# A change to a kernel

A Trainium2 kernel in raw Bass. Each change is traced through the code before it is run; then its result is given, and at the end why.

## The inputs

From the reference program:

~~~python
kernel_name = 'mk_hybrid_d1_jaxref_r4_1b2991'
~~~

The reference program's inputs, by name, type and shape:

~~~text
L0_attn_a_x: float32 [2, 1024, 1024]
L0_attn_a_w_attn: float32 [3072, 1024]
L0_attn_a_w_proj: float32 [1024, 1024]
L0_attn_a_adapter_wte: float32 [10, 1024]
L0_attn_a_gating: float32 [1]
L0_attn_b_Wqk_w: float32 [256, 1024]
L0_attn_b_Wqk_b: float32 [256]
L0_attn_b_Wv_w: float32 [128, 1024]
L0_attn_b_Wv_b: float32 [128]
L0_attn_b_Wo_w: float32 [1024, 128]
L0_attn_b_Wo_b: float32 [1024]
L0_ffn_W_base: float32 [1024, 1024]
L0_ffn_b_base: float32 [1024]
L0_ffn_W_router: float32 [8, 1024]
L0_ffn_b_router: float32 [8]
L0_ffn_lora_A: float32 [8, 1024, 16]
L0_ffn_lora_B: float32 [8, 16, 1024]
~~~

## The kernel

This version passes the check below. Parts that the changes do not touch are left out, as marked.

~~~python
from contextlib import ExitStack
import concourse.bass as bass
from concourse import mybir
F32 = mybir.dt.float32
F32R = mybir.dt.float32r
BF16 = mybir.dt.bfloat16
ALU = mybir.AluOpType
ACT = mybir.ActivationFunctionType
AX = mybir.AxisListType
P = 128
B = 2
T = 1024
C = 1024
TT = T // P
CC = C // P
HALF = 512
NH, HD = 32, 32
G = NH * HD // P
AK = 10
NE, R = 8, 16
NHB, HDB = 8, 16
GB = NHB // 4
EPS = 1e-5
MASKED = -1e30
SCALE_A = HD ** -0.5
SCALE_ADAPTER = C ** -0.5
SCALE_B_OUT = (NHB * HDB) ** -0.5
LAG = 3
RING = 4
AH = 3
PHASES = 11
PRODUCTS = ((0, 0), (0, 1), (1, 0))
class Heads:
    def __init__(self, causal):
        halves = [(t, h) for t in range(TT) for h in range(2)]
        if causal:
            self.main = [(t, max(t * P, h * HALF), (h + 1) * HALF) for t, h in halves if t * P < (h + 1) * HALF]
            self.max = [(t, h * HALF, min((h + 1) * HALF, (t + 1) * P), t if h == 0 else 4 + t)
                        for t, h in halves if h * HALF < (t + 1) * P]
        else:
            self.main = [(t, h * HALF, (h + 1) * HALF) for t, h in halves]
            self.max = [(t, h * HALF, (h + 1) * HALF, t + TT * h) for t, h in halves]
        self.causal = causal
        self.n = len(self.main)
        self.items = self.n + 1
        self.slots = 4 * self.n
        self.groups = G if causal else GB
        self.heads = 4 * self.groups
        self.pair = 1 if causal else 2
        self.lead = self.n + 6
        self.scale = SCALE_A if causal else 1.0
        self.last = [max(i for i, c in enumerate(self.main) if c[1] // HALF == h) for h in range(2)]
HA, HB = Heads(True), Heads(False)
def build_program(nc, x_in, w_qkv, w_proj, adapter, gating, rope_cos, rope_sin, w_base, b_base, w_lora_in,
                  b_router, w_lora_out, wb_qkv, bb_qkv, wb_out, bb_out, out):
    with ExitStack() as ctx:
# ... lines 57 to 68 left out
            def split(self, name, shape):
                return [self(f"{name}_{s}", shape, F32R) for s in ("hi", "lo")]
        def sem(name):
            return ctx.enter_context(nc.semaphore(name))
        def scratch(name, shape):
            return nc.dram_tensor(name, shape, F32, kind="Internal").ap()
        def raw(ap):
            return ap.bitcast(F32)
# ... lines 77 to 87 left out
        X = dense("X", [P, TT, C], F32)
# ... lines 89 to 103 left out
        at = early.split("at", [P, CC, AK])
# ... lines 105 to 120 left out
        att = Region(keep.at)
# ... lines 122 to 125 left out
        qst = att("qst", [98, 4, T], F32R)
        kst = att("kst", [98, 4, T], F32R)
        prob = att("prob", [P, 3, HALF], F32)
        phl = att.split("prob", [P, 2, HALF])
        vst = att("vst", [P, TT, 4, 96], F32R)
        src = [att.split(f"src{p}", [P, T]) for p in "qk"]
        turn = att("turn", [P, T], F32)
        rot = att("rot", [P, T], F32)
        vt = att("vt", [P, T], F32)
        y = att("y", [P, T], F32)
        den = att("den", [P, T], F32)
        rden = att("rden", [P, T], F32)
        y_tmp = att("y_tmp", [32, HALF], F32)
        ak_cur = att("ak_cur", [P, 2, 4 * AK], F32R)
        m_part = att("m_part", [P, 2, 16], F32)
# ... lines 141 to 146 left out
        banks = ctx.enter_context(nc.psum_tensor("banks", [P, 8, HALF], F32))
        AUX = banks[:, 0:2, :].rearrange("p b n -> p (b n)")
# ... lines 149 to 165 left out
        LN_DVE = 8
# ... lines 167 to 182 left out
        SA, SB = AttentionSems("a_"), AttentionSems("b_")
# ... lines 184 to 186 left out
        den_in, r_done, rd_out, rden_in = sem("den_in"), sem("r_done"), sem("rd_out"), sem("rden_in")
        y_mul, yt_out = sem("y_mul"), sem("yt_out")
# ... lines 189 to 201 left out
        SD, SO = DenseSems("d_", 4), DenseSems("o_", 1)
# ... lines 203 to 207 left out
        F_DVE = 14
        out_st = sem("out_st")
        def settle(eng):
            eng.sem_inc(passed, 1)
# ... lines 212 to 275 left out
        def pe_norm(pe, b, n):
            i = 4 * b + n
            for t in range(TT):
# ... lines 279 to 281 left out
                for c in range(CC):
                    last = pe.transpose(norm_bank(t)[:, c, :], xn[:, t % 2, c * P:(c + 1) * P], ident[:])
                last.then_inc(ln_tr, 1)
        def main_bank(k):
            return banks[:, 4 + k % 2, :]
        def max_bank(i):
            return banks[:, 2 + i % 2, :]
        def pe_max(pe, H, S, b, g, v, first=False, last=False):
            j, i = divmod(v, H.n)
            if last and v > H.slots:
                return
            if i == 0 and not (first and v == 0):
                n = H.items * (j - 1) + H.n
                pe.wait_ge(S.m_ready, H.heads * b + 4 * g + j)
                pe.wait_ge(S.max_used, H.items * (H.heads * b + 4 * g) + n - 1)
                pe.transpose(max_bank(n)[0:TT, 0:P], m_part[:, (j - 1) % 2, 0:TT], ident[:]).then_inc(S.max_ready, 1)
            if last and j >= 4:
                return
            n = H.items * j + i
            if i == 0:
                pe.wait_ge(S.stk_in[j % 4], 96 * (H.groups * b + g + j // 4 + 1))
            if not (first and n < 2):
                pe.wait_ge(S.max_used, H.items * (H.heads * b + 4 * g) + n - 1)
            qt, k0, k1, _ = H.max[i]
            diag = H.causal and k1 == (qt + 1) * P
# ... lines 307 to 312 left out
            mm.then_inc(S.max_ready, 1)
        def dve_max(dve, H, S, b, g, v, first=False, last=False):
            j, i = divmod(v, H.n)
            hb = H.heads * b + 4 * g
            if last and v > H.slots:
                return
            if i == 0 and not (first and v == 0):
                n, h = H.items * (j - 1) + H.n, j - 1
                dve.wait_ge(S.max_ready, H.items * hb + n + 1)
                if not (first and h < 2):
                    dve.wait_ge(S.aug_in[h % 2], 32 * (H.heads // 2 * b + 2 * g + h // 2))
                bank = max_bank(n)[0:TT, 0:P]
                dve.tensor_scalar(m_row[0][:, h % 2, :], bank, -1.0, None, ALU.mult).then_inc(S.mh_done, 1)
                dve.wait_ge(S.mh_done, hb + h + 1)
                dve.scalar_tensor_tensor(out=m_row[1][:, h % 2, :], in0=bank, scalar=-1.0,
                                         in1=raw(m_row[0][:, h % 2, :]), op0=ALU.mult,
                                         op1=ALU.subtract).then_inc(S.max_used, 1)
            if last and j >= 4:
                return
            n = H.items * j + i
            _, k0, k1, col = H.max[i]
            dve.wait_ge(S.max_ready, H.items * hb + n + 1)
            dve.tensor_reduce(m_part[:, j % 2, col:col + 1], max_bank(n)[:, 0:k1 - k0], AX.X,
                              ALU.max).then_inc(S.max_used, 1)
            if i == H.n - 1:
                lo, n2 = (4, 4) if H.causal else (0, TT)
                dve.wait_ge(S.max_used, H.items * hb + n + 1)
                dve.tensor_tensor(m_part[:, j % 2, lo:lo + n2], m_part[:, j % 2, lo:lo + n2],
                                  m_part[:, j % 2, 8:8 + n2], ALU.max).then_inc(S.m_ready, 1)
        def sp_max_rows(sp, H, S, b, g, h):
            sp.wait_ge(S.max_used, H.items * (H.heads * b + 4 * g + h + 1))
            settle(sp)
            for s in range(2):
                sp.dma_start(raw(qst[96 + s:97 + s, h % 4, :]), raw(m_row[s][:, h % 2, :])).then_inc(S.aug_in[h % 2], 16)
        def sp_stack(sp, H, S, b, g, h, first=False):
            width = HD if H.causal else HDB
            at_row = h * width if H.causal else (4 * g + h) * width
            rows = slice(at_row, at_row + width)
            if H.causal:
                sp.wait_ge(S.src_lo, 2 * H.groups * b + 2 * g + 2)
            else:
                sp.wait_ge(S.src_lo, 2 * b + 2)
            if not first:
                settle(sp)
                sp.wait_ge(S.pv_done, H.slots * (H.groups * b + g - 1) + H.n * (h + 1))
            settle(sp)
            for stack, part, order in ((qst, 0, (0, 1, 0)), (kst, 1, (0, 0, 1))):
                for i, s in enumerate(order):
                    sp.dma_start(raw(stack[32 * i:32 * i + width, h, :]),
                                 raw(src[part][s][rows, :])).then_inc(S.stk_in[h], 16)
        def pe_scores(pe, H, S, b, g, k, first=False):
            j, c = divmod(k, H.n)
            u = H.slots * (H.groups * b + g) + k
            if c == 0:
                pe.wait_ge(S.aug_in[j % 2], 32 * (H.heads // 2 * b + 2 * g + j // 2 + 1))
            if not (first and k < 2):
                pe.wait_ge(S.exp_done, u - 1)
            kt, q0, q1 = H.main[c]
            diag = H.causal and q0 == kt * P
            bank = main_bank(k)
            mm = pe.matmul(bank[:, 0:q1 - q0], kst[:, j % 4, kt * P:(kt + 1) * P], qst[:, j % 4, q0:q1],
                           start=True, stop=True)
            if diag:
                mm = pe.matmul(bank[:, 0:P], ident16[:], mask_main[:], start=False, stop=True, skip_group_check=True)
            mm.then_inc(S.st_ready, 1)
        def act_exp(act, H, S, b, g, k, ring, first=False):
            kt, q0, q1 = H.main[k % H.n]
            u = H.slots * (H.groups * b + g) + k
            act.wait_ge(S.st_ready, u + 1)
            if not (first and k < 3):
                act.wait_ge(S.lo_done, u - 2)
            act.activation(prob[:, (ring + k) % 3, 0:q1 - q0], main_bank(k)[:, 0:q1 - q0], ACT.Exp,
                           scale=H.scale).then_inc(S.exp_done, 1)
        def act_hi(act, H, S, b, g, k, ring, first=False):
            kt, q0, q1 = H.main[k % H.n]
            u = H.slots * (H.groups * b + g) + k
            act.wait_ge(S.exp_done, u + 1)
            if not (first and k < 2):
                act.wait_ge(S.pv_done, u - 1)
            act.copy(phl[0][:, k % 2, 0:q1 - q0], prob[:, (ring + k) % 3, 0:q1 - q0]).then_inc(S.hi_done, 1)
        def dve_lo(dve, H, S, b, g, k, ring):
            kt, q0, q1 = H.main[k % H.n]
            u = H.slots * (H.groups * b + g) + k
            dve.wait_ge(S.hi_done, u + 1)
            dve.tensor_tensor(phl[1][:, k % 2, 0:q1 - q0], prob[:, (ring + k) % 3, 0:q1 - q0],
                              raw(phl[0][:, k % 2, 0:q1 - q0]), ALU.subtract).then_inc(S.lo_done, 1)
        def pe_pv(pe, H, S, b, g, k, first=False):
            if k < 0:
                g, k = g - 1, k + H.slots
            j, c = divmod(k, H.n)
            kt, q0, q1 = H.main[c]
            half = q0 // HALF
            u = H.slots * (H.groups * b + g) + k
            pe.wait_ge(S.lo_done, u + 1)
            if H.causal:
                v_stat = vst[:, kt, j, :]
                if k == 0:
                    pe.wait_ge(S.v_lo, H.groups * b + g + 1)
            else:
                v_stat = vsb[:, kt, 4 * g + j, :]
            if kt == 0 and j % H.pair == 0 and not (first and j == 0):
                pe.wait_ge(S.y_done, 2 * ((H.heads * b + 4 * g + j) // H.pair if not H.causal else H.heads * b + 4 * g + j)
                           - 1 + half)
            for s in range(2):
                mm = pe.matmul(banks[0:96, 6 + half, q0 - half * HALF:q1 - half * HALF], v_stat,
                               phl[s][:, k % 2, 0:q1 - q0], start=(kt == 0 and s == 0 and j % H.pair == 0),
                               stop=True,
                               skip_group_check=True)
            mm.then_inc(S.pv_done, 1)
        def y_index(H, b, g, j, half):
            per = H.heads // H.pair
            return 2 * (per * b + 4 // H.pair * g + j // H.pair) + half
        def act_y(act, H, S, b, g, j, half, first=False):
            n = y_index(H, b, g, j, half)
            act.wait_ge(S.pv_done, H.slots * (H.groups * b + g) + H.n * j + H.last[half] + 1)
            if not (first and j // H.pair == 0 and half == 0):
                act.wait_ge(S.y_done, n)
            row = 32 * (j % 4) if H.causal else 32 * ((4 * g + j) // 2)
            act.copy(y_tmp[:], banks[32:64, 6 + half, :])
            act.copy(den[row:row + 32, half * HALF:(half + 1) * HALF], banks[64:96, 6 + half, :]).then_inc(S.y_tmp, 1)
        def dve_y(dve, H, S, b, g, j, half):
            n = y_index(H, b, g, j, half)
            dve.wait_ge(S.y_tmp, n + 1)
            row = 32 * (j % 4) if H.causal else 32 * ((4 * g + j) // 2)
            dve.tensor_tensor(y[row:row + 32, half * HALF:(half + 1) * HALF], banks[0:32, 6 + half, :], y_tmp[:],
                              ALU.add).then_inc(S.y_done, 1)
# ... lines 439 to 442 left out
                        yield (AUX[:, h * HALF:(h + 1) * HALF], wq[part][a][:, c, :],
                               xt[x][:, c, h * HALF:(h + 1) * HALF], c == 0 and (a, x) == (0, 0),
                               c == CC - 1 and (a, x) == PRODUCTS[-1])
        Q_SLOTS, K_SLOTS, V_SLOTS = range(2, 10), range(10, 18), range(20, 28)
        PER_SLOT = 6
        def pe_a_part(pe, b, g, p):
            pe.wait_ge(SA.w_lo, 3 * G * b + 3 * g + p + 1)
            if p == 0:
                pe.wait_ge(SA.v_lo, G * b + g)
            else:
                pe.wait_ge(SA.raw_in, 2 * G * b + 2 * g + p)
        def pe_a_adapter(pe, b, g):
            pe.wait_ge(ak_in, G * b + g + 1)
            pe.wait_ge(SA.src_lo, 2 * G * b + 2 * g + 1)
            pe.wait_ge(a_vt_in, G * b + g + 1)
            for h in range(2):
                for n, (a, x) in enumerate(PRODUCTS):
                    mm = pe.matmul(AUX[0:4 * AK, h * HALF:(h + 1) * HALF], ak_cur[:, a, :],
                                   src[0][x][:, h * HALF:(h + 1) * HALF], start=n == 0, stop=n == 2)
            mm.then_inc(asc_ready, 1)
        def dve_a_adapter_keys(dve, b, g, first=False):
            dve.wait_ge(asc_ready, G * b + g)
            dve.tensor_copy(ak_cur[:], raw(ak_all[:, g, :, :])).then_inc(ak_in, 1)
        def pe_a_values(pe, b, g):
            pe.wait_ge(asc_in, G * b + g + 1)
            for t in range(TT):
                mm = pe.transpose(AUX[:, t * P:(t + 1) * P], vt[:, t * P:(t + 1) * P], ident[:])
            mm.then_inc(SA.aux, 1)
        def turned_values():
            return AUX.rearrange("p (t j d) -> p t j d", t=TT, d=HD)
        def act_a_values(act, b, g):
            act.wait_ge(SA.aux, G * b + g + 1)
            act.wait_ge(SA.pv_done, HA.slots * (G * b + g))
            act.copy(vst[:, :, :, 0:HD], turned_values()).then_inc(SA.v_hi, 1)
        def dve_a_values(dve, b, g):
            dve.wait_ge(SA.v_hi, G * b + g + 1)
            dve.tensor_tensor(vst[:, :, :, HD:2 * HD], turned_values(), raw(vst[:, :, :, 0:HD]),
                              ALU.subtract).then_inc(SA.v_lo, 1)
        def act_a_copy_out(act, b, g, p):
            if p < 3:
                act.wait_ge(SA.proj_done, 3 * G * b + 3 * g + p + 1)
            else:
                act.wait_ge(asc_ready, G * b + g + 1)
            if p == 2:
                act.copy(vt[:], AUX).then_inc(a_vt_in, 1)
                return
            if p == 0:
                act.wait_ge(asc_out, 16 * (G * b + g))
# ... lines 491 to 497 left out
        def act_a_rope_hi(act, b, g, p):
            act.wait_ge(rope_done, 2 * G * b + 2 * g + p + 1)
            act.wait_ge(SA.stk_in[3], 96 * (G * b + g))
            act.copy(src[p][0][:], turn[:]).then_inc(SA.src_hi, 1)
        def dve_a_rope(dve, b, g, p):
            n = 2 * G * b + 2 * g + p
            dve.wait_ge(SA.raw_in, n + 1)
            dve.wait_ge(rope_done, n)
            settle(dve)
            dve.stream_shuffle(rot[:], turn[:], [(i + HD // 2) % HD for i in range(HD)]).then_inc(turned, 1)
            dve.wait_ge(turned, n + 1)
            dve.tensor_tensor(rot[:], rot[:], sin[:], ALU.mult).then_inc(sin_done, 1)
        def pool_a_rope(pool, b, g, p):
            n = 2 * G * b + 2 * g + p
            pool.wait_ge(turned, n + 1)
            pool.tensor_tensor(turn[:], turn[:], cos[:], ALU.mult).then_inc(cos_done, 1)
            pool.wait_ge(cos_done, n + 1)
            pool.wait_ge(sin_done, n + 1)
            pool.tensor_tensor(turn[:], turn[:], rot[:], ALU.add).then_inc(rope_done, 1)
            pool.wait_ge(SA.src_hi, n + 1)
            pool.tensor_tensor(src[p][1][:], turn[:], raw(src[p][0][:]), ALU.subtract).then_inc(SA.src_lo, 1)
        def sp_a_weights(sp, b, g, p):
            n = 3 * G * b + 3 * g + p
            sp.wait_ge(SA.w_lo, n)
            settle(sp)
            sp.dma_start(wq_raw[:], w_qkv[g, p]).then_inc(SA.w_in, 16)
        def pool_a_weights(pool, b, g, p, first=False):
# ... lines 525 to 547 left out
        def dve_a_result_reciprocals(dve, b, g):
            n = G * b + g
            dve.wait_ge(den_in, 16 * n + 16)
            dve.wait_ge(rd_out, 16 * n)
            dve.reciprocal(r_col[:], d_col[:]).then_inc(r_done, 1)
        def pool_a_result(pool, b, g):
            n = G * b + g
            pool.wait_ge(rden_in, 64 * n + 64)
            pool.tensor_tensor(rden[:], y[:], rden[:], ALU.mult).then_inc(y_mul, 1)
# ... lines 557 to 565 left out
        def pe_a_group(pe, b, g, first, more):
# ... lines 567 to 569 left out
            for k in range(HA.slots):
                if k + 1 < HA.slots or more:
                    pe_scores(pe, HA, SA, b, g, k + 1)
                if k == 0:
                    pe_a_values(pe, b, g)
                pe_max(pe, HA, SA, b, g, k + HA.lead, last=not more)
                for slots, p, products in parts:
                    if k not in slots:
                        continue
                    if k == slots[0]:
                        pe_a_part(pe, b, g + 1, p)
                    for _ in range(PER_SLOT):
                        o, a, x, start, stop = next(products)
                        mm = pe.matmul(o, a, x, start=start, stop=stop)
                    if k == slots[-1]:
                        mm.then_inc(SA.proj_done, 1)
                if k == 34 and more:
                    pe_a_adapter(pe, b, g + 1)
                if k > 0 or not first:
                    pe_pv(pe, HA, SA, b, g, k - 1, first)
        def act_a_group(act, b, g, first, more):
            for k in range(HA.slots):
                if k + 1 < HA.slots or more:
                    act_exp(act, HA, SA, b, g, k + 1, 0, first)
                act_hi(act, HA, SA, b, g, k, 0, first)
                if k == 0:
                    act_a_values(act, b, g)
                j, c = divmod(k, HA.n)
                if c == 10:
                    if j == 0 and not first:
                        act.wait_ge(den_in, 16 * (G * b + g))
                    act_y(act, HA, SA, b, g, j, 0, first)
                if c == 0 and k > 0:
                    act_y(act, HA, SA, b, g, j - 1, 1, first)
                if k == 0 and not first:
                    act_y(act, HA, SA, b, g - 1, 3, 1)
                if more:
                    for at_k, p in ((10, 0), (18, 1), (28, 2), (35, 3)):
                        if k == at_k:
                            act_a_copy_out(act, b, g + 1, p)
                    for at_k, p in ((15, 0), (23, 1)):
                        if k == at_k:
                            act_a_rope_hi(act, b, g + 1, p)
        def dve_a_group(dve, b, g, first, more):
            for k in range(HA.slots):
                dve_max(dve, HA, SA, b, g, k + HA.lead, last=not more)
                dve_lo(dve, HA, SA, b, g, k, 0)
                if k == 0:
                    dve_a_values(dve, b, g)
                j, c = divmod(k, HA.n)
                if c == 10:
                    if j == 0:
                        dve.wait_ge(y_mul, G * b + g)
                    dve_y(dve, HA, SA, b, g, j, 0)
                if c == 0 and k > 0:
                    dve_y(dve, HA, SA, b, g, j - 1, 1)
                if k == 0 and not first:
                    dve_y(dve, HA, SA, b, g - 1, 3, 1)
                if k == 3 and not first:
                    dve_a_result_reciprocals(dve, b, g - 1)
                if more:
                    if k in (11, 19):
                        dve_a_rope(dve, b, g + 1, 0 if k == 11 else 1)
                    if k == 30:
                        dve_a_adapter_keys(dve, b, g + 1)
        def pool_a_group(pool, b, g, first, more):
            if not first:
                pool_a_result(pool, b, g - 1)
            for p in range(3):
                if more and p < 2:
                    pool_a_rope(pool, b, g + 1, p)
                if more >= 2:
                    pool_a_weights(pool, b, g + 2, p)
        def sp_a_group(sp, b, g, first, more):
            for k in range(HA.slots):
                if k in (0, 15, 22) and more >= 2:
                    sp_a_weights(sp, b, g + 2, (0, 15, 22).index(k))
                if k == 1:
                    sp_stack(sp, HA, SA, b, g, 3, first)
                if k == 2 and not first:
                    sp_a_result_denominators(sp, b, g - 1)
                if k == 10 and not first:
                    sp_a_result_store(sp, b, g - 1)
                if k in (26, 27, 38) and more:
                    sp_stack(sp, HA, SA, b, g + 1, (26, 27, 38).index(k))
                if (k + 6) % HA.n == 0 and ((k + 6) // HA.n < 4 or more):
                    sp_max_rows(sp, HA, SA, b, g, (k + 6) // HA.n)
                if k == 36 and more:
                    sp_a_adapter_store(sp, b, g + 1)
        def groups(eng, b, body):
            body(eng, b, 0, True, G - 1)
            with eng.Fori(1, G - 2) as g:
                body(eng, b, g, False, 2)
            body(eng, b, G - 2, False, 1)
            body(eng, b, G - 1, False, 0)
# ... lines 665 to 693 left out
            pool_a_result(pool, b, G - 1)
        def pe_a(pe, b):
            for p in range(3):
                pe_a_part(pe, b, 0, p)
                for o, a, x, start, stop in pe_project(p):
                    mm = pe.matmul(o, a, x, start=start, stop=stop)
                mm.then_inc(SA.proj_done, 1)
            pe_a_adapter(pe, b, 0)
            pe.wait_ge(SA.fill, 2 * b + 2)
            for v in range(HA.lead):
                pe_max(pe, HA, SA, b, 0, v, first=True)
            pe_scores(pe, HA, SA, b, 0, 0, first=True)
            groups(pe, b, pe_a_group)
            pe_pv(pe, HA, SA, b, G, -1)
        def act_a(act, b):
            act_a_copy_out(act, b, 0, 0)
            act_a_rope_hi(act, b, 0, 0)
            act_a_copy_out(act, b, 0, 1)
            act_a_rope_hi(act, b, 0, 1)
            act_a_copy_out(act, b, 0, 2)
            act_a_copy_out(act, b, 0, 3)
            act_exp(act, HA, SA, b, 0, 0, 0, first=True)
            groups(act, b, act_a_group)
            act_y(act, HA, SA, b, G - 1, 3, 1)
        def dve_a(dve, b):
            dve.wait_ge(tab_in, 32 * b + 32)
            for p in range(2):
                dve_a_rope(dve, b, 0, p)
            dve_a_adapter_keys(dve, b, 0)
            for v in range(HA.lead):
                dve_max(dve, HA, SA, b, 0, v, first=True)
            groups(dve, b, dve_a_group)
            dve_y(dve, HA, SA, b, G - 1, 3, 1)
            dve_a_result_reciprocals(dve, b, G - 1)
        CH_ROWS = [min(3, G - 3 * c) * 4 * AK for c in range(AH)]
        def sp_adapter(sp, b):
# ... lines 730 to 1034 left out
        def sp_b(sp, b):
# ... lines 1036 to 1044 left out
            for g in range(GB):
                for k in range(HB.slots):
                    if g + 1 < GB and k in (18, 34, 50):
                        sp_stack(sp, HB, SB, b, g + 1, (18, 34, 50).index(k))
                    if g and k == 1:
                        sp_stack(sp, HB, SB, b, g, 3)
                    if (k + 6) % HB.n == 0 and ((k + 6) // HB.n < 4 or g + 1 < GB):
                        sp_max_rows(sp, HB, SB, b, g, (k + 6) // HB.n)
        def pool_b(pool, b):
            for i, (part, value) in enumerate(((qst[0:96, :, :], 0.0), (kst[0:96, :, :], 0.0), (kst[96:98, :, :], 1.0))):
                pool.memset(raw(part), value).then_inc(SB.fill, 1)
                pool.wait_ge(SB.fill, 8 * b + i + 1)
                settle(pool)
# ... lines 1058 to 1063 left out
        def pe_b(pe, b):
# ... lines 1065 to 1080 left out
            for g in range(GB):
                for k in range(HB.slots):
                    if k + 1 < HB.slots or g + 1 < GB:
                        pe_scores(pe, HB, SB, b, g, k + 1)
                    pe_max(pe, HB, SB, b, g, k + HB.lead, last=g == GB - 1)
                    if k or g:
                        pe_pv(pe, HB, SB, b, g, k - 1, g == 0)
            pe_pv(pe, HB, SB, b, GB, -1)
        def act_b(act, b):
            for p in range(3):
                act.wait_ge(SB.w_in, 16 * (3 * b + p) + 16)
# ... lines 1092 to 1107 left out
            for g in range(GB):
                ring = HB.slots * g % 3
                for k in range(HB.slots):
                    if k + 1 < HB.slots or g + 1 < GB:
                        act_exp(act, HB, SB, b, g, k + 1, ring, g == 0)
                    act_hi(act, HB, SB, b, g, k, ring, g == 0)
                    if k % (2 * HB.n) == 0 and (k or g):
                        for half in range(2):
                            act_y(act, HB, SB, b, *((g, k // HB.n - 1) if k else (g - 1, 3)), half, g == 0)
            for half in range(2):
                act_y(act, HB, SB, b, GB - 1, 3, half)
            act.wait_ge(by_y, b + 1)
            act.copy(xt[0][:, 0, :], y[:]).then_inc(by_hi, 1)
        def turned_b(odd):
            return AUX.rearrange("p (t j d) -> p t j d", t=TT, d=HDB)[:, :, odd::2, :]
        def dve_b(dve, b):
# ... lines 1124 to 1137 left out
            for g in range(GB):
                ring = HB.slots * g % 3
                for k in range(HB.slots):
                    dve_max(dve, HB, SB, b, g, k + HB.lead, last=g == GB - 1)
                    dve_lo(dve, HB, SB, b, g, k, ring)
                    if k % (2 * HB.n) == 0 and (k or g):
                        for half in range(2):
                            dve_y(dve, HB, SB, b, *((g, k // HB.n - 1) if k else (g - 1, 3)), half)
            for half in range(2):
                dve_y(dve, HB, SB, b, GB - 1, 3, half)
            dve.wait_ge(SB.y_done, NHB * (b + 1))
            dve.reciprocal(rden[:], den[:]).then_inc(by_r, 1)
            dve.wait_ge(by_r, b + 1)
            dve.scalar_tensor_tensor(out=y[:], in0=y[:], scalar=SCALE_B_OUT, in1=rden[:], op0=ALU.mult,
# ... lines 1152 to 1283 left out
def kernel(L0_attn_a_x, L0_attn_a_w_attn, L0_attn_a_w_proj, L0_attn_a_adapter_wte, L0_attn_a_gating,
# ... lines 1285 to 1293 left out
    halves = lambda w_: f32(w_).reshape(2, HALF, CC, P).transpose(0, 3, 2, 1)
# ... lines 1295 to 1301 left out
    arrays = {
# ... lines 1303 to 1307 left out
        "rope_cos": np.tile(np.concatenate([cos_t, cos_t]), (4, 1)),
        "rope_sin": np.tile(np.concatenate([-sin_t, sin_t]), (4, 1)),
# ... lines 1310 to 1321 left out
    for name, a in arrays.items():
        arrays[name] = np.ascontiguousarray(a)
        args[name] = nc.dram_tensor(name + "_dram", a.shape, F32, kind="ExternalInput").ap()
    args["out"] = nc.dram_tensor("out_dram", (B, T, C), F32, kind="ExternalOutput").ap()
# ... lines 1326 to 1329 left out
~~~

## The check

Each version is built for the chip and then run in the instruction-level simulator with its race detector on. The run must end, and the outputs must be finite and agree with the reference within bounds. A version can fail by a data race, a semaphore race, a deadlock, NaN or inf, wrong values, a read of memory that it has not written, or a refusal by the build. The simulator fills memory that was never written with NaN and refuses most reads of bytes that still belong to an earlier tile. The race detector takes semaphore waits and drains, with what follows from them, as order. Queue order serves between TensorE's matmuls and transposes, except in the row-tile case below; on another engine it does not order a compute instruction's write after an earlier compute instruction's read, whatever the distance. It also counts as data races, when nothing orders them, two engines on one PSUM bank and 32-partition quadrant, reads included; two matmuls from different row tiles of one tiling mode into one bank and quadrant; and two Pool instructions in which different Q7 cores both read or both write the same 16 partitions, the cores being counted from each operand's start partition. A wait on an engine's compute instruction covers its earlier compute instructions. Most reads of SBUF or PSUM bytes last written under another tensor's name are refused, padding included.

## Change 1, to the kernel above

~~~diff
--- before.py
+++ after.py
@@ -32,14 +32,16 @@
 PRODUCTS = ((0, 0), (0, 1), (1, 0))
 class Heads:
     def __init__(self, causal):
-        halves = [(t, h) for t in range(TT) for h in range(2)]
         if causal:
-            self.main = [(t, max(t * P, h * HALF), (h + 1) * HALF) for t, h in halves if t * P < (h + 1) * HALF]
-            self.max = [(t, h * HALF, min((h + 1) * HALF, (t + 1) * P), t if h == 0 else 4 + t)
-                        for t, h in halves if h * HALF < (t + 1) * P]
+            order = ((0, 1), (1, 1), (7, 1), (0, 0), (2, 1), (6, 1), (3, 1), (2, 0), (5, 1), (4, 1), (1, 0), (3, 0))
         else:
-            self.main = [(t, h * HALF, (h + 1) * HALF) for t, h in halves]
-            self.max = [(t, h * HALF, (h + 1) * HALF, t + TT * h) for t, h in halves]
+            order = ((0, 1), *((t + 1 - h, h) for t in range(TT - 1) for h in (1, 0)), (TT - 1, 0))
+        self.main = [(t, max(t * P, h * HALF) if causal else h * HALF, (h + 1) * HALF) for t, h in order]
+        if causal:
+            order = ((2, 0), (3, 0), (4, 0), (0, 0), (5, 0), (6, 0), (6, 1), (1, 0), (7, 0), (5, 1), (4, 1), (7, 1))
+            self.max = [(t, h * HALF, min((h + 1) * HALF, (t + 1) * P), t if h == 0 else 4 + t) for t, h in order]
+        else:
+            self.max = [(t, h * HALF, (h + 1) * HALF, t + TT * h) for t in range(TT) for h in range(2)]
         self.causal = causal
         self.n = len(self.main)
         self.items = self.n + 1
@@ -126,7 +128,7 @@
         qst = att("qst", [98, 4, T], F32R)
         kst = att("kst", [98, 4, T], F32R)
         prob = att("prob", [P, 3, HALF], F32)
-        phl = att.split("prob", [P, 2, HALF])
+        phl = att.split("prob", [P, 3, HALF])
         vst = att("vst", [P, TT, 4, 96], F32R)
         src = [att.split(f"src{p}", [P, T]) for p in "qk"]
         turn = att("turn", [P, T], F32)
@@ -134,7 +136,7 @@
         vt = att("vt", [P, T], F32)
         y = att("y", [P, T], F32)
         den = att("den", [P, T], F32)
-        rden = att("rden", [P, T], F32)
+        rden = vt
         y_tmp = att("y_tmp", [32, HALF], F32)
         ak_cur = att("ak_cur", [P, 2, 4 * AK], F32R)
         m_part = att("m_part", [P, 2, 16], F32)
@@ -284,20 +286,26 @@
                 last.then_inc(ln_tr, 1)
         def main_bank(k):
             return banks[:, 4 + k % 2, :]
+        def max_index(H, j, i, first):
+            if i == 0:
+                return 0 if first and j == 0 else H.items * j - 1
+            return H.items * j + i
+        def turn_index(H, j, last):
+            return H.items * j - (1 if last and j == 4 else 0)
         def max_bank(i):
             return banks[:, 2 + i % 2, :]
         def pe_max(pe, H, S, b, g, v, first=False, last=False):
             j, i = divmod(v, H.n)
-            if last and v > H.slots:
+            if last and v > H.slots + 1:
                 return
-            if i == 0 and not (first and v == 0):
-                n = H.items * (j - 1) + H.n
+            if i == 1 and not (first and v == 1):
+                n = turn_index(H, j, last)
                 pe.wait_ge(S.m_ready, H.heads * b + 4 * g + j)
                 pe.wait_ge(S.max_used, H.items * (H.heads * b + 4 * g) + n - 1)
                 pe.transpose(max_bank(n)[0:TT, 0:P], m_part[:, (j - 1) % 2, 0:TT], ident[:]).then_inc(S.max_ready, 1)
             if last and j >= 4:
                 return
-            n = H.items * j + i
+            n = max_index(H, j, i, first)
             if i == 0:
                 pe.wait_ge(S.stk_in[j % 4], 96 * (H.groups * b + g + j // 4 + 1))
             if not (first and n < 2):
@@ -313,11 +321,11 @@
             mm.then_inc(S.max_ready, 1)
         def dve_max(dve, H, S, b, g, v, first=False, last=False):
             j, i = divmod(v, H.n)
+            if last and v > H.slots + 1:
+                return
             hb = H.heads * b + 4 * g
-            if last and v > H.slots:
-                return
-            if i == 0 and not (first and v == 0):
-                n, h = H.items * (j - 1) + H.n, j - 1
+            if i == 1 and not (first and v == 1):
+                n, h = turn_index(H, j, last), j - 1
                 dve.wait_ge(S.max_ready, H.items * hb + n + 1)
                 if not (first and h < 2):
                     dve.wait_ge(S.aug_in[h % 2], 32 * (H.heads // 2 * b + 2 * g + h // 2))
@@ -329,7 +337,7 @@
                                          op1=ALU.subtract).then_inc(S.max_used, 1)
             if last and j >= 4:
                 return
-            n = H.items * j + i
+            n = max_index(H, j, i, first)
             _, k0, k1, col = H.max[i]
             dve.wait_ge(S.max_ready, H.items * hb + n + 1)
             dve.tensor_reduce(m_part[:, j % 2, col:col + 1], max_bank(n)[:, 0:k1 - k0], AX.X,
@@ -339,8 +347,8 @@
                 dve.wait_ge(S.max_used, H.items * hb + n + 1)
                 dve.tensor_tensor(m_part[:, j % 2, lo:lo + n2], m_part[:, j % 2, lo:lo + n2],
                                   m_part[:, j % 2, 8:8 + n2], ALU.max).then_inc(S.m_ready, 1)
-        def sp_max_rows(sp, H, S, b, g, h):
-            sp.wait_ge(S.max_used, H.items * (H.heads * b + 4 * g + h + 1))
+        def sp_max_rows(sp, H, S, b, g, h, last=False):
+            sp.wait_ge(S.max_used, H.items * (H.heads * b + 4 * g) + turn_index(H, h + 1, last) + 1)
             settle(sp)
             for s in range(2):
                 sp.dma_start(raw(qst[96 + s:97 + s, h % 4, :]), raw(m_row[s][:, h % 2, :])).then_inc(S.aug_in[h % 2], 16)
@@ -387,18 +395,18 @@
             kt, q0, q1 = H.main[k % H.n]
             u = H.slots * (H.groups * b + g) + k
             act.wait_ge(S.exp_done, u + 1)
-            if not (first and k < 2):
-                act.wait_ge(S.pv_done, u - 1)
-            act.copy(phl[0][:, k % 2, 0:q1 - q0], prob[:, (ring + k) % 3, 0:q1 - q0]).then_inc(S.hi_done, 1)
+            if not (first and k < 3):
+                act.wait_ge(S.pv_done, u - 2)
+            act.copy(phl[0][:, (ring + k) % 3, 0:q1 - q0], prob[:, (ring + k) % 3, 0:q1 - q0]).then_inc(S.hi_done, 1)
         def dve_lo(dve, H, S, b, g, k, ring):
             kt, q0, q1 = H.main[k % H.n]
             u = H.slots * (H.groups * b + g) + k
             dve.wait_ge(S.hi_done, u + 1)
-            dve.tensor_tensor(phl[1][:, k % 2, 0:q1 - q0], prob[:, (ring + k) % 3, 0:q1 - q0],
-                              raw(phl[0][:, k % 2, 0:q1 - q0]), ALU.subtract).then_inc(S.lo_done, 1)
-        def pe_pv(pe, H, S, b, g, k, first=False):
+            dve.tensor_tensor(phl[1][:, (ring + k) % 3, 0:q1 - q0], prob[:, (ring + k) % 3, 0:q1 - q0],
+                              raw(phl[0][:, (ring + k) % 3, 0:q1 - q0]), ALU.subtract).then_inc(S.lo_done, 1)
+        def pe_pv(pe, H, S, b, g, k, ring, first=False):
             if k < 0:
-                g, k = g - 1, k + H.slots
+                g, k, ring = g - 1, k + H.slots, ring - H.slots
             j, c = divmod(k, H.n)
             kt, q0, q1 = H.main[c]
             half = q0 // HALF
@@ -406,26 +414,25 @@
             pe.wait_ge(S.lo_done, u + 1)
             if H.causal:
                 v_stat = vst[:, kt, j, :]
-                if k == 0:
-                    pe.wait_ge(S.v_lo, H.groups * b + g + 1)
+                if c == 0 and j in (0, 3):
+                    pe.wait_ge(S.v_lo, 2 * (H.groups * b + g) + (1 if j == 0 else 2))
             else:
                 v_stat = vsb[:, kt, 4 * g + j, :]
             if kt == 0 and j % H.pair == 0 and not (first and j == 0):
-                pe.wait_ge(S.y_done, 2 * ((H.heads * b + 4 * g + j) // H.pair if not H.causal else H.heads * b + 4 * g + j)
-                           - 1 + half)
+                pe.wait_ge(S.y_done, y_index(H, b, g, j, half) - 1)
             for s in range(2):
                 mm = pe.matmul(banks[0:96, 6 + half, q0 - half * HALF:q1 - half * HALF], v_stat,
-                               phl[s][:, k % 2, 0:q1 - q0], start=(kt == 0 and s == 0 and j % H.pair == 0),
+                               phl[s][:, (ring + k) % 3, 0:q1 - q0], start=(kt == 0 and s == 0 and j % H.pair == 0),
                                stop=True,
                                skip_group_check=True)
             mm.then_inc(S.pv_done, 1)
         def y_index(H, b, g, j, half):
             per = H.heads // H.pair
-            return 2 * (per * b + 4 // H.pair * g + j // H.pair) + half
+            return 2 * (per * b + 4 // H.pair * g + j // H.pair) + 1 - half
         def act_y(act, H, S, b, g, j, half, first=False):
             n = y_index(H, b, g, j, half)
             act.wait_ge(S.pv_done, H.slots * (H.groups * b + g) + H.n * j + H.last[half] + 1)
-            if not (first and j // H.pair == 0 and half == 0):
+            if not (first and j // H.pair == 0 and half == 1):
                 act.wait_ge(S.y_done, n)
             row = 32 * (j % 4) if H.causal else 32 * ((4 * g + j) // 2)
             act.copy(y_tmp[:], banks[32:64, 6 + half, :])
@@ -443,12 +450,20 @@
                         yield (AUX[:, h * HALF:(h + 1) * HALF], wq[part][a][:, c, :],
                                xt[x][:, c, h * HALF:(h + 1) * HALF], c == 0 and (a, x) == (0, 0),
                                c == CC - 1 and (a, x) == PRODUCTS[-1])
-        Q_SLOTS, K_SLOTS, V_SLOTS = range(2, 10), range(10, 18), range(20, 28)
-        PER_SLOT = 6
-        def pe_a_part(pe, b, g, p):
+        Q_SLOTS, K_SLOTS, V_SLOTS = range(2, 10), range(11, 19), range(21, 29)
+        COPY_OUT = (10, 19, 29, 37)
+        ROPE_DVE, ROPE_HI = (12, 21), (15, 24)
+        ADAPTER, TURN_V = 36, 40
+        Y_CHUNK = ((1, 0), (0, 2))
+        RECIPROCALS = 5
+        WEIGHTS, STACKS = (0, 32, 37), (26, 27, 38, 1)
+        DENOMINATORS, STORE, ADAPTER_STORE = 4, 12, 39
+        PROJECTION = 6 * CC
+        def pe_a_part(pe, b, g, p, first=False):
             pe.wait_ge(SA.w_lo, 3 * G * b + 3 * g + p + 1)
             if p == 0:
-                pe.wait_ge(SA.v_lo, G * b + g)
+                if not first:
+                    pe.wait_ge(SA.v_lo, 2 * (G * b + g))
             else:
                 pe.wait_ge(SA.raw_in, 2 * G * b + 2 * g + p)
         def pe_a_adapter(pe, b, g):
@@ -468,22 +483,30 @@
             for t in range(TT):
                 mm = pe.transpose(AUX[:, t * P:(t + 1) * P], vt[:, t * P:(t + 1) * P], ident[:])
             mm.then_inc(SA.aux, 1)
-        def turned_values():
-            return AUX.rearrange("p (t j d) -> p t j d", t=TT, d=HD)
-        def act_a_values(act, b, g):
+        def turned_values(part):
+            heads = slice(0, 3) if part == 0 else slice(3, 4)
+            return heads, AUX.rearrange("p (t j d) -> p t j d", t=TT, d=HD)[:, :, heads, :]
+        def act_a_values(act, b, g, part, first=False):
             act.wait_ge(SA.aux, G * b + g + 1)
-            act.wait_ge(SA.pv_done, HA.slots * (G * b + g))
-            act.copy(vst[:, :, :, 0:HD], turned_values()).then_inc(SA.v_hi, 1)
-        def dve_a_values(dve, b, g):
-            dve.wait_ge(SA.v_hi, G * b + g + 1)
-            dve.tensor_tensor(vst[:, :, :, HD:2 * HD], turned_values(), raw(vst[:, :, :, 0:HD]),
+            if not first:
+                act.wait_ge(SA.pv_done, HA.slots * (G * b + g - 1) + HA.n * (3 + part))
+            if part:
+                act.wait_ge(SA.v_lo, 2 * (G * b + g) + 1)
+            heads, values = turned_values(part)
+            act.copy(vst[:, :, heads, 0:HD], values).then_inc(SA.v_hi, 1)
+        def dve_a_values(dve, b, g, part):
+            dve.wait_ge(SA.v_hi, 2 * (G * b + g) + part + 1)
+            heads, values = turned_values(part)
+            dve.tensor_tensor(vst[:, :, heads, HD:2 * HD], values, raw(vst[:, :, heads, 0:HD]),
                               ALU.subtract).then_inc(SA.v_lo, 1)
-        def act_a_copy_out(act, b, g, p):
+        def act_a_copy_out(act, b, g, p, first=False):
             if p < 3:
                 act.wait_ge(SA.proj_done, 3 * G * b + 3 * g + p + 1)
             else:
                 act.wait_ge(asc_ready, G * b + g + 1)
             if p == 2:
+                if not first:
+                    act.wait_ge(yt_out, 16 * (G * b + g - 1))
                 act.copy(vt[:], AUX).then_inc(a_vt_in, 1)
                 return
             if p == 0:
@@ -570,91 +593,95 @@
             for k in range(HA.slots):
                 if k + 1 < HA.slots or more:
                     pe_scores(pe, HA, SA, b, g, k + 1)
-                if k == 0:
-                    pe_a_values(pe, b, g)
                 pe_max(pe, HA, SA, b, g, k + HA.lead, last=not more)
                 for slots, p, products in parts:
                     if k not in slots:
                         continue
                     if k == slots[0]:
                         pe_a_part(pe, b, g + 1, p)
-                    for _ in range(PER_SLOT):
+                    at, n = slots.index(k), len(slots)
+                    for _ in range(PROJECTION * at // n, PROJECTION * (at + 1) // n):
                         o, a, x, start, stop = next(products)
                         mm = pe.matmul(o, a, x, start=start, stop=stop)
                     if k == slots[-1]:
                         mm.then_inc(SA.proj_done, 1)
-                if k == 34 and more:
+                if k == ADAPTER and more:
                     pe_a_adapter(pe, b, g + 1)
-                if k > 0 or not first:
-                    pe_pv(pe, HA, SA, b, g, k - 1, first)
+                if k == TURN_V and more:
+                    pe_a_values(pe, b, g + 1)
+                if k > 1 or not first:
+                    pe_pv(pe, HA, SA, b, g, k - 2, 0, first)
         def act_a_group(act, b, g, first, more):
             for k in range(HA.slots):
                 if k + 1 < HA.slots or more:
                     act_exp(act, HA, SA, b, g, k + 1, 0, first)
                 act_hi(act, HA, SA, b, g, k, 0, first)
-                if k == 0:
-                    act_a_values(act, b, g)
+                for at_k, p in zip(COPY_OUT, range(4)):
+                    if k == at_k and more:
+                        act_a_copy_out(act, b, g + 1, p, first)
                 j, c = divmod(k, HA.n)
-                if c == 10:
-                    if j == 0 and not first:
-                        act.wait_ge(den_in, 16 * (G * b + g))
-                    act_y(act, HA, SA, b, g, j, 0, first)
-                if c == 0 and k > 0:
-                    act_y(act, HA, SA, b, g, j - 1, 1, first)
-                if k == 0 and not first:
-                    act_y(act, HA, SA, b, g - 1, 3, 1)
+                for half, at_c in Y_CHUNK:
+                    if c == at_c and j > 0:
+                        if j == 1 and half == 1 and not first:
+                            act.wait_ge(den_in, 16 * (G * b + g))
+                        act_y(act, HA, SA, b, g, j - 1, half, first)
+                    elif c == at_c and not first:
+                        act_y(act, HA, SA, b, g - 1, 3, half)
+                if k == 1 and not first:
+                    act_a_values(act, b, g, 1)
+                if k == TURN_V + 1 and more:
+                    act_a_values(act, b, g + 1, 0)
                 if more:
-                    for at_k, p in ((10, 0), (18, 1), (28, 2), (35, 3)):
-                        if k == at_k:
-                            act_a_copy_out(act, b, g + 1, p)
-                    for at_k, p in ((15, 0), (23, 1)):
+                    for at_k, p in zip(ROPE_HI, range(2)):
                         if k == at_k:
                             act_a_rope_hi(act, b, g + 1, p)
         def dve_a_group(dve, b, g, first, more):
             for k in range(HA.slots):
                 dve_max(dve, HA, SA, b, g, k + HA.lead, last=not more)
                 dve_lo(dve, HA, SA, b, g, k, 0)
-                if k == 0:
-                    dve_a_values(dve, b, g)
                 j, c = divmod(k, HA.n)
-                if c == 10:
-                    if j == 0:
-                        dve.wait_ge(y_mul, G * b + g)
-                    dve_y(dve, HA, SA, b, g, j, 0)
-                if c == 0 and k > 0:
-                    dve_y(dve, HA, SA, b, g, j - 1, 1)
-                if k == 0 and not first:
-                    dve_y(dve, HA, SA, b, g - 1, 3, 1)
-                if k == 3 and not first:
+                for half, at_c in Y_CHUNK:
+                    if c == at_c and j > 0:
+                        if j == 1 and half == 1 and not first:
+                            dve.wait_ge(y_mul, G * b + g)
+                        dve_y(dve, HA, SA, b, g, j - 1, half)
+                    elif c == at_c and not first:
+                        dve_y(dve, HA, SA, b, g - 1, 3, half)
+                if k == 1 and not first:
+                    dve_a_values(dve, b, g, 1)
+                if k == TURN_V + 1 and more:
+                    dve_a_values(dve, b, g + 1, 0)
+                if k == RECIPROCALS and not first:
                     dve_a_result_reciprocals(dve, b, g - 1)
                 if more:
-                    if k in (11, 19):
-                        dve_a_rope(dve, b, g + 1, 0 if k == 11 else 1)
+                    if k in ROPE_DVE:
+                        dve_a_rope(dve, b, g + 1, ROPE_DVE.index(k))
                     if k == 30:
                         dve_a_adapter_keys(dve, b, g + 1)
         def pool_a_group(pool, b, g, first, more):
             if not first:
                 pool_a_result(pool, b, g - 1)
+            for p in range(2):
+                if more:
+                    pool_a_rope(pool, b, g + 1, p)
             for p in range(3):
-                if more and p < 2:
-                    pool_a_rope(pool, b, g + 1, p)
                 if more >= 2:
                     pool_a_weights(pool, b, g + 2, p)
         def sp_a_group(sp, b, g, first, more):
             for k in range(HA.slots):
-                if k in (0, 15, 22) and more >= 2:
-                    sp_a_weights(sp, b, g + 2, (0, 15, 22).index(k))
-                if k == 1:
+                if k in WEIGHTS and more >= 2:
+                    sp_a_weights(sp, b, g + 2, WEIGHTS.index(k))
+                if k == STACKS[3]:
                     sp_stack(sp, HA, SA, b, g, 3, first)
-                if k == 2 and not first:
+                if k == DENOMINATORS and not first:
                     sp_a_result_denominators(sp, b, g - 1)
-                if k == 10 and not first:
+                if k == STORE and not first:
                     sp_a_result_store(sp, b, g - 1)
-                if k in (26, 27, 38) and more:
-                    sp_stack(sp, HA, SA, b, g + 1, (26, 27, 38).index(k))
-                if (k + 6) % HA.n == 0 and ((k + 6) // HA.n < 4 or more):
-                    sp_max_rows(sp, HA, SA, b, g, (k + 6) // HA.n)
-                if k == 36 and more:
+                if k in STACKS[:3] and more:
+                    sp_stack(sp, HA, SA, b, g + 1, STACKS.index(k))
+                if (k + 5) % HA.n == 0 and ((k + 5) // HA.n < 4 or more):
+                    sp_max_rows(sp, HA, SA, b, g, (k + 5) // HA.n, last=not more)
+                if k == ADAPTER_STORE and more:
                     sp_a_adapter_store(sp, b, g + 1)
         def groups(eng, b, body):
             body(eng, b, 0, True, G - 1)
@@ -694,36 +721,44 @@
             pool_a_result(pool, b, G - 1)
         def pe_a(pe, b):
             for p in range(3):
-                pe_a_part(pe, b, 0, p)
+                pe_a_part(pe, b, 0, p, first=True)
                 for o, a, x, start, stop in pe_project(p):
                     mm = pe.matmul(o, a, x, start=start, stop=stop)
                 mm.then_inc(SA.proj_done, 1)
             pe_a_adapter(pe, b, 0)
+            pe_a_values(pe, b, 0)
             pe.wait_ge(SA.fill, 2 * b + 2)
             for v in range(HA.lead):
                 pe_max(pe, HA, SA, b, 0, v, first=True)
             pe_scores(pe, HA, SA, b, 0, 0, first=True)
             groups(pe, b, pe_a_group)
-            pe_pv(pe, HA, SA, b, G, -1)
+            for k in (-2, -1):
+                pe_pv(pe, HA, SA, b, G, k, 0)
         def act_a(act, b):
             act_a_copy_out(act, b, 0, 0)
             act_a_rope_hi(act, b, 0, 0)
             act_a_copy_out(act, b, 0, 1)
             act_a_rope_hi(act, b, 0, 1)
-            act_a_copy_out(act, b, 0, 2)
+            act_a_copy_out(act, b, 0, 2, first=True)
             act_a_copy_out(act, b, 0, 3)
+            for part in range(2):
+                act_a_values(act, b, 0, part, first=True)
             act_exp(act, HA, SA, b, 0, 0, 0, first=True)
             groups(act, b, act_a_group)
-            act_y(act, HA, SA, b, G - 1, 3, 1)
+            for half in (1, 0):
+                act_y(act, HA, SA, b, G - 1, 3, half)
         def dve_a(dve, b):
             dve.wait_ge(tab_in, 32 * b + 32)
             for p in range(2):
                 dve_a_rope(dve, b, 0, p)
             dve_a_adapter_keys(dve, b, 0)
+            for part in range(2):
+                dve_a_values(dve, b, 0, part)
             for v in range(HA.lead):
                 dve_max(dve, HA, SA, b, 0, v, first=True)
             groups(dve, b, dve_a_group)
-            dve_y(dve, HA, SA, b, G - 1, 3, 1)
+            for half in (1, 0):
+                dve_y(dve, HA, SA, b, G - 1, 3, half)
             dve_a_result_reciprocals(dve, b, G - 1)
         CH_ROWS = [min(3, G - 3 * c) * 4 * AK for c in range(AH)]
         def sp_adapter(sp, b):
@@ -1048,8 +1083,8 @@
                         sp_stack(sp, HB, SB, b, g + 1, (18, 34, 50).index(k))
                     if g and k == 1:
                         sp_stack(sp, HB, SB, b, g, 3)
-                    if (k + 6) % HB.n == 0 and ((k + 6) // HB.n < 4 or g + 1 < GB):
-                        sp_max_rows(sp, HB, SB, b, g, (k + 6) // HB.n)
+                    if (k + 5) % HB.n == 0 and ((k + 5) // HB.n < 4 or g + 1 < GB):
+                        sp_max_rows(sp, HB, SB, b, g, (k + 5) // HB.n, last=g + 1 == GB)
         def pool_b(pool, b):
             for i, (part, value) in enumerate(((qst[0:96, :, :], 0.0), (kst[0:96, :, :], 0.0), (kst[96:98, :, :], 1.0))):
                 pool.memset(raw(part), value).then_inc(SB.fill, 1)
@@ -1083,9 +1118,10 @@
                     if k + 1 < HB.slots or g + 1 < GB:
                         pe_scores(pe, HB, SB, b, g, k + 1)
                     pe_max(pe, HB, SB, b, g, k + HB.lead, last=g == GB - 1)
-                    if k or g:
-                        pe_pv(pe, HB, SB, b, g, k - 1, g == 0)
-            pe_pv(pe, HB, SB, b, GB, -1)
+                    if k > 1 or g:
+                        pe_pv(pe, HB, SB, b, g, k - 2, HB.slots * g, g == 0)
+            for k in (-2, -1):
+                pe_pv(pe, HB, SB, b, GB, k, HB.slots * GB)
         def act_b(act, b):
             for p in range(3):
                 act.wait_ge(SB.w_in, 16 * (3 * b + p) + 16)
@@ -1111,10 +1147,10 @@
                     if k + 1 < HB.slots or g + 1 < GB:
                         act_exp(act, HB, SB, b, g, k + 1, ring, g == 0)
                     act_hi(act, HB, SB, b, g, k, ring, g == 0)
-                    if k % (2 * HB.n) == 0 and (k or g):
-                        for half in range(2):
-                            act_y(act, HB, SB, b, *((g, k // HB.n - 1) if k else (g - 1, 3)), half, g == 0)
-            for half in range(2):
+                    for half, at_c in Y_CHUNK:
+                        if k % (2 * HB.n) == at_c and (k > at_c or g):
+                            act_y(act, HB, SB, b, *((g, k // HB.n - 1) if k > at_c else (g - 1, 3)), half, g == 0)
+            for half in (1, 0):
                 act_y(act, HB, SB, b, GB - 1, 3, half)
             act.wait_ge(by_y, b + 1)
             act.copy(xt[0][:, 0, :], y[:]).then_inc(by_hi, 1)
@@ -1140,10 +1176,10 @@
                 for k in range(HB.slots):
                     dve_max(dve, HB, SB, b, g, k + HB.lead, last=g == GB - 1)
                     dve_lo(dve, HB, SB, b, g, k, ring)
-                    if k % (2 * HB.n) == 0 and (k or g):
-                        for half in range(2):
-                            dve_y(dve, HB, SB, b, *((g, k // HB.n - 1) if k else (g - 1, 3)), half)
-            for half in range(2):
+                    for half, at_c in Y_CHUNK:
+                        if k % (2 * HB.n) == at_c and (k > at_c or g):
+                            dve_y(dve, HB, SB, b, *((g, k // HB.n - 1) if k > at_c else (g - 1, 3)), half)
+            for half in (1, 0):
                 dve_y(dve, HB, SB, b, GB - 1, 3, half)
             dve.wait_ge(SB.y_done, NHB * (b + 1))
             dve.reciprocal(rden[:], den[:]).then_inc(by_r, 1)
~~~

### Trace

1. The hunks, in order.
 - Heads: new `main` and `max` orders, causal and not.
 - `phl` grows to 3 slots; `rden = vt`.
 - `max_index`/`turn_index`: the transpose moves from i == 0 to i == 1 (banks 2, 3; max_ready, max_used).
 - `sp_max_rows`: its wait count changes.
 - `act_hi`, `dve_lo`, `pe_pv`: ring of three, pv_done `u - 2`, v_lo counted twice per group, y_done through `y_index`.
 - `y_index`: half 1 comes first.
 - Schedule constants; `pe_a_part(first)`.
 - Values copied in two parts (AUX, vst).
 - Group bodies: pv lags two slots, `Y_CHUNK`, and value turning moves to slot 40 of the previous group.
 - Prologues and tails of A; the same lag and y order in B.

2. Does the causal `main` hold? It has 12 entries: (0,1),(1,1),(7,1),(0,0),(2,1),(6,1),(3,1),(2,0),(5,1),(4,1),(1,0),(3,0). Half 1 has t = 0..7 and half 0 has t = 0..3, each once. (0,1) and (0,0) come first in their halves, so `start` clears banks 7 and 6 at the right place. `last` is [11, 9]. The causal `max` has (0..7, 0) and (4..7, 1), twelve in all, and the last entry closes the head. Closed.

3. The non-causal `main`, run by hand: `(0, 1)`, then `(t + 1 - h, h)` for h in (1, 0). At t=0, h=1 gives (0,1) and h=0 gives (1,0). At t=1: (1,1),(2,0). At t=6: (6,1),(7,0). Then `(TT - 1, 0)` = (7,0). The list is (0,1),(0,1),(1,0),(1,1),(2,0),…,(6,1),(7,0),(7,0). Its length is 16, so n and the counts hold. Yet (0,0) and (7,1) are missing, while (0,1) and (7,0) occur twice. `last` is [15, 13].

4. What follows in `pe_pv` for HB? `start=(kt == 0 and s == 0 and j % H.pair == 0)` is never true for half 0, since no half-0 chunk has kt 0. Bank 6 is never cleared in B, and key tile 0 is never added to queries 0..511. By the Trainium skill's PSUM page, a matmul without first_mm adds where the bit is set and overwrites where it is clear, so stale sums may enter. In half 1 tile 7 is lost. Wrong values follow, with no error from the chip.

5. The same test guards the WAR wait: `if kt == 0 and j % H.pair == 0 and not (first and j == 0): pe.wait_ge(S.y_done, y_index(...) - 1)`. For half 0 it never runs in B. Does another line order the next pair's bank 6 writes after the reads of the previous pair? Take b=0, g=0, the pair of heads 2, 3. The first half-0 chunk is k = 34 (c=2), issued in PE slot 36. The previous pair's reads of bank 6 are `act_y` half 0 (partitions 32:96) and `dve_y` half 0 (0:32), both in slot 34 (`Y_CHUNK` (0, 2): 34 % 32 == 2), after `act_hi(34)` and `dve_lo(34)`.

6. PE waits up to pv 34.
 - lo_done ≥ 35 reaches `dve_lo(34)`, which precedes `dve_y` in that slot; through hi_done it reaches `act_hi(34)`, which precedes `act_y`.
 - `pe_scores(37)`: exp_done ≥ 36 reaches exp 35, issued first in ACT slot 34.
 - `pe_max` at v = 58 (j=3, i=10), n = 61: max_used ≥ 60 reaches item 59, v = 56, DVE slot 34 again and ahead of `dve_lo`.
 - pv 32 and 33 (both (0,1)) wait y_done ≥ 2·1 + 0 − 1 = 1: only the half-1 y of pair 0, which has y index 0. The half-0 y has index 1 and would need y_done ≥ 2.
 - m_ready and stk_in concern earlier or unrelated work.
 None covers the slot-34 reads of bank 6.

7. The opposite direction: do the readers finish before the writer by their own waits? `act_y` half 0 waits pv_done ≥ 16·1 + 15 + 1 = 32, which pv 31 meets. PE may then run 32, 33 and 34 while ACT copies bank 6. `dve_y` needs y_tmp 2, later still. The write of `banks[0:96, 6, :]` is therefore unordered with both reads, on shared quadrants. The chip raises PSUM_COLLISION for such a pair, and the check counts it as a data race.

8. Is anything earlier, in A? Max item numbers: head j has i=0 at 13j − 1, transpose 13j, i=1 at 13j + 1, and i=11 at 13j + 11 = 13(j+1) − 2, contiguous. On `last` the j=4 matmul is absent and the transpose takes 51. Four heads give 52 items. Sound.

9. Bank reuse in A: the (0,1) chunk of head N waits y_done ≥ 2N − 1, the half-1 y of head N − 1 (index 2N − 2). The (0,0) chunk waits 2N, the half-0 y. Half 1 ends at c=9, pv in slot 11, y at the next c=0; half 0 ends at c=11, pv in slot 1, y at c=2. No cycle.

10. The ring of three: `act_hi` u overwrites the slot of u − 3, and pv_done ≥ u − 2 covers that read. In B, `ring` equals slots·g mod 3 in both engines and PE passes the unreduced product; equal modulo 3. The two `phl` tensors grow by 4 KiB per partition together, and dropping `rden` frees 4 KiB.

11. `rden = vt`: `act_a_copy_out` p=2 for group g+1 waits yt_out ≥ 16·(G·b + g), the store of group g − 1. The load into rden for g − 1 follows y half 0 in slot 2, after `act_a_values(g, 1)` in ACT slot 1 awaited SA.aux, hence PE's reads of vt. The store's own waits are left out. vst: part 0 waits pv 36 of the previous group, part 1 waits 48; pv waits v_lo 2n+1 and 2n+2. AUX: `pe_a_part` p=0 waits both parts. These hold as printed.

12. Weighing: the non-causal order is wrong by construction. It costs the clear, the y_done wait of bank 6 and two key chunks per head. The unordered PE write against the ACT and DVE reads of bank 6 is met during the run, at the second pair of B, while the wrong values show only at the final comparison. The forecast is a data race on bank 6, with wrong values as the second candidate.

Verdict before the run: it fails with a data race (chance of passing: 3 in 100).

### Result

The version failed with a data race.

~~~text
PsumBankConflict: PSUM bank conflict (core 0): PE WRITE(banks) and the earlier DVE READ(banks) both use PSUM bank 6, partitions 0-31, and nothing orders them: the earlier instruction is DVE instruction #1395 and engine PE is only synchronized with DVE instructions through #1394.
Prior Instruction I-8762 : DVE TensorTensor wait:S[b_y_tmp]>=R[DVE_tmp_8759] out=[dt.float32@y_118_set:[[1024, 32], [1, 512]]] in=[dt.float32@banks_set+3072:[[4096, 32], [1, 512]], dt.float32@y_tmp_120_set:[[512, 32], [1, 512]]] op=AluOpType.add  update:S[b_y_done]++1
Current Instruction I-15696 :  PE Matmult wait:S[b_lo_done]>=R[PE_tmp_15675] out=[dt.float32@banks_set+3072:[[4096, 96], [1, 512]]] in=[dt.float32r@prob_hi_108_set+512:[[1536, 128], [1, 512]], dt.float32r@vsb_127_set+960:[[6144, 128], [1, 96]]] start_tensor_calc=False stop_tensor_calc=True tile_size=(128, 128) tile_position=(0, 0) 
~~~

## Trying a fix

Steps 3 and 5 to 7 found this: offset 3072 is bank 6, `vsb` offset 960 is tile 1, head 2, chunk 34. PE waits only b_lo_done; DVE #1395 is the y read. Half 0 needs tile 0, restoring clear and wait: `t + h` lists every chunk once.

~~~diff
--- before.py
+++ after.py
@@ -36,5 +36,5 @@
             order = ((0, 1), (1, 1), (7, 1), (0, 0), (2, 1), (6, 1), (3, 1), (2, 0), (5, 1), (4, 1), (1, 0), (3, 0))
         else:
-            order = ((0, 1), *((t + 1 - h, h) for t in range(TT - 1) for h in (1, 0)), (TT - 1, 0))
+            order = ((0, 1), *((t + h, h) for t in range(TT - 1) for h in (1, 0)), (TT - 1, 0))
         self.main = [(t, max(t * P, h * HALF) if causal else h * HALF, (h + 1) * HALF) for t, h in order]
         if causal:
~~~

The order becomes (0,1),(1,1),(0,0),(2,1),…,(7,1),(6,0),(7,0), with `last` still [15, 13]. Chunk (0,0) at c=2 clears bank 6 and waits y_done for both halves of the previous pair. PE reaches it in slot 4, after the slot-2 reads can proceed, so no cycle appears. Counts and space stay unchanged. The remaining risk is an ordering fault in left-out lines around `rden = vt` or between the batches. Chance of passing: 88 in 100.

The patched version passed the check.

The run confirms the forecast: no race, deadlock or wrong value is reported, though the patched version was not run on a chip. The patch cures the fault and gives up nothing of the change. The cause's "PE waits only b_lo_done" is too narrow: that is the wait of the named matmul, and `pe_scores` and `pe_max` also wait exp_done and max_used in slot 36. The risk that the forecast named in left-out lines did not show in this run.

## Why change 1 failed

The deciding rule comes from the check and the PSUM page of the Trainium skill: two engines on one bank and quadrant must be ordered. Before the change the non-causal order began (0,0),(0,1), so the `kt == 0` wait came ahead of every other write of a new pair in each half. A chip would be harmed: an overlap raises `PSUM_COLLISION`, and two key chunks per head are missing on any schedule (not run).

The trace in hindsight. The forecast was right, for the real cause. Steps 3, 5 and 6 decided it and hold: the list recounts to 16 entries without (0,0) and (7,1), k = 34 falls in PE slot 36, and PE's waits end at `dve_lo(34)`, just before `dve_y`. One phrase of step 1 is false, without effect on the forecast: the non-causal `max` keeps its old order, and only the non-causal `main` is new. Step 11 relied in part on left-out lines, the stores and loads of `rden`. The result settles that the race is met before any comparison of values; the ACT read of bank 6 that step 5 also named is not reported. The wrong values of step 4 never came to a comparison. The patched version does not have them, since its order holds every chunk once and (0,0) first in half 0.

To carry over. When a loop order is rewritten as a formula, expand it fully and check that every pair occurs once, then find each wait and start flag keyed to a particular element such as `kt == 0` and confirm that the element still comes first in its half.
